# A change to a kernel

A Trainium2 kernel in raw Bass. Each change is traced through the code before it is run; then its result is given, and at the end why.

## The inputs

From the reference program:

~~~python
kernel_name = 'mk_vit_tower_d1_tok_img1024_r4_b172aa'
~~~

The reference program's inputs, by name, type and shape:

~~~text
x: float32 [8, 256, 256, 1]
L0_tok_Wa: float32 [1024, 1]
L0_tok_ba: float32 [1]
L0_tok_Wd1: float32 [3072, 3]
L0_tok_bd1: float32 [3]
L0_tok_Wd2: float32 [12288, 3]
L0_tok_bd2: float32 [3]
L0_tok_Wd3: float32 [49152, 3]
L0_tok_bd3: float32 [3]
L0_attn_A: float32 [64]
L0_attn_Wb: float32 [256, 64]
L0_attn_bb: float32 [64]
L0_attn_Wc: float32 [64, 256]
L0_attn_bc: float32 [256]
L0_attn_Wd: float32 [256, 256]
L0_attn_bd: float32 [256]
L0_attn_Wdelta: float32 [256, 64]
L0_attn_bdelta: float32 [64]
L0_ffn_clip_x: float32 [1]
L0_ffn_clip_down: float32 [1]
L0_ffn_w_gate: float32 [704, 256]
L0_ffn_w_up: float32 [704, 256]
L0_ffn_w_down: float32 [256, 704]
~~~

## The kernel

This version passes the check below. Parts that the changes do not touch are left out, as marked.

~~~python
from contextlib import ExitStack
import concourse.bass as bass
from concourse import mybir
def build_tower(nc, x, dot_weights, mixer_weights, channel_params, row_params, gate_rows, up_rows, down_rows, out):
    fp32, bf16, i16 = mybir.dt.float32, mybir.dt.bfloat16, mybir.dt.int16
    ALU, ACT, AX = mybir.AluOpType, mybir.ActivationFunctionType, mybir.AxisListType
    ABSMAX = bass.bass_isa.ReduceOp.absmax
    P = 128
    IMAGES, T, C, _ = x.shape
    HALVES = 2
    B = IMAGES // HALVES
    S = P // B
    R = T // S
    CH = C // P
    HID = P // 2
    INTER = down_rows.shape[2] - HID
    NT = INTER // P
    REST = INTER - NT * P
    TILES = NT + 1
    BLK = 512
    NBLK = HALVES * P * R // BLK
    TPB = BLK // P
    PAIR = B // 2 * T
    QMAX = 127.0
    EPS = 1e-5
    NW = 10
    A_, V_, H_, D_ = range(4)
    REF_ORDER = (H_, V_, D_)
    with ExitStack() as ctx:
        def sb(name, shape, dt=fp32):
            return ctx.enter_context(nc.sbuf_tensor(name, shape, dt))
        def sem(name):
            return ctx.enter_context(nc.semaphore(name))
# ... lines 34 to 36 left out
            def take(self, shape, dt=fp32, size=4):
                n = 1
                for k in shape[1:]:
                    n *= k
                words = n * size // 4
                v = self.tensor[0:shape[0], self.at:self.at + words]
                self.at += words
                assert self.at <= self.floats
                if dt != fp32:
                    v = v.bitcast(dt)
                names = "abcde"[:len(shape) - 1]
                sizes = dict(zip(names, shape[1:]))
                return v.rearrange(f"p ({' '.join(names)}) -> p {' '.join(names)}", **sizes) if len(names) > 1 else v
            def clear(self):
                self.at = 0
        early = Arena("early", R * C // 4 + R * C // 16 + 2 * HALVES * R * C + 2 * (R * C + R * C // 4 + R * C // 16))
        raw = Arena("raw", 3 * TILES * C * 3 // 2)
        middle = Arena("middle", 5 * HALVES * (R * C // 4 + R * C // 16 + R * C // 64))
        state_mem = Arena("state_mem", (7 * HALVES + 4 + 2 * HALVES) * PAIR)
# ... lines 56 to 129 left out
        wscale = sb("wscale", [P, 3, TILES])
# ... lines 131 to 134 left out
        wg_q = wg_f[:, 0:TILES // 2, :].rearrange("p t c -> p (t c)").bitcast(bf16).rearrange("p (t c) -> p t c", t=TILES)
        wu_q = wu_f[:, 0:TILES // 2, :].rearrange("p t c -> p (t c)").bitcast(bf16).rearrange("p (t c) -> p t c", t=TILES)
        wdn_q = wdn_f[:, 0:CH // 2, :].rearrange("p a i -> p (a i)").bitcast(bf16).rearrange("p (a i) -> p a i", a=CH)
        wqT = sb("wqT", [P, 36, P], bf16)
        diag = sb("diag", [P, CH, P])
        dn_row = sb("dn_row", [P, C])
        out_row = sb("out_row", [P, C])
# ... lines 142 to 145 left out
        xscale = sb("xscale", [P, 1])
        xinv = sb("xinv", [P, 1])
        gscale = sb("gscale", [P, 2, TILES])
        state_mem.clear()
        xq_i = state_mem.take([P, HALVES, R, C], i16, 2)
# ... lines 151 to 157 stand in the diff
        amax = sb("amax", [P, NU // 2])
        amaxg = sb("amaxg", [P, NU // 2])
        amax1 = sb("amax1", [P, 1])
        ascale = sb("ascale", [P, 1])
# ... lines 162 to 170 stand in the diff
        bank = [ctx.enter_context(nc.psum_tensor(f"bank{n}", [P, 512], fp32)) for n in range(8)]
# ... lines 172 to 177 stand in the diff
        gate_in, up_in, down_in = sem("gate_in"), sem("up_in"), sem("down_in")
        consts, pool_seq = sem("consts"), sem("pool_seq")
        ident_ready = sem("ident_ready")
        dve_seq, act_seq = sem("dve_seq"), sem("act_seq")
        bands = [sem(f"bands{n}") for n in range(HALVES)]
        bT_psum = [sem(f"bT_psum{n}") for n in range(HALVES)]
        bT_ready = [sem(f"bT_ready{n}") for n in range(HALVES)]
        dots_done, part_ready, logits_done = sem("dots_done"), sem("part_ready"), sem("logits_done")
        z_ready, ez_ready, wts_ready, v_ready = sem("z_ready"), sem("ez_ready"), sem("wts_ready"), sem("v_ready")
        var_ready, rstd_ready, nmr_ready = sem("var_ready"), sem("rstd_ready"), sem("nmr_ready")
        xn_ready, xn_late_ready, xnT_psum, xnT_ready = sem("xn_ready"), sem("xn_late_ready"), sem("xnT_psum"), sem("xnT_ready")
        proj_done, relu_ready, sp_ready = sem("proj_done"), sem("relu_ready"), sem("sp_ready")
        bbar_ready = sem("bbar_ready")
        alog_ready, edn_ready, eup_ready, hT_ready = sem("alog_ready"), sem("edn_ready"), sem("eup_ready"), sem("hT_ready")
        mix_done, mix_added, bias3_ready = sem("mix_done"), sem("mix_added"), sem("bias3_ready")
        acol_a, acol_b, acol_ready = sem("acol_a"), sem("acol_b"), sem("acol_ready")
        winv_ready, wi_ready, wq_ready = sem("winv_ready"), sem("wi_ready"), sem("wq_ready")
        wqT_psum, wqT_ready = sem("wqT_psum"), sem("wqT_ready")
        diag_ready, dn_psum = sem("diag_ready"), sem("dn_psum")
        clip_e = sem("clip_e")
        xmax_ready, gmax_ready, xinv_ready = sem("xmax_ready"), sem("gmax_ready"), sem("xinv_ready")
        xqi_ready, gscale_ready = sem("xqi_ready"), sem("gscale_ready")
# ... lines 200 to 208 stand in the diff
            def mark(self, instruction):
                self.n += 1
                instruction.then_inc(self.semaphore, 1)
                return self.n
            def wait(self, n):
                self.engine.wait_ge(self.semaphore, n)
            def link(self, instruction):
                self.wait(self.mark(instruction))
        units = []
        for k in range(NBLK):
            units += [(t, k, None) for t in range(NT)]
            if k % 2:
                units.append((NT, k - 1, k))
        unit_of = {}
        for u, (t, k0, k1) in enumerate(units):
            unit_of[t, k0] = u
            if k1 is not None:
                unit_of[t, k1] = u
        UNITS_BY_BLOCK = [sum(1 for _, k0, k1 in units if max(k0, k1 or 0) <= k) for k in range(NBLK)]
        QUANT_ORDER, BLOCK_DONE = [], {}
        for k in range(NBLK):
# ... lines 230 to 237 stand in the diff
            xv = x.rearrange("(h b) (s r) c o -> h (b s) r (c o)", h=HALVES, s=S)
            sp_eng.dma_start(xt[:, 0, 0:R // 2, :], xv[0][:, 0:R // 2, :]).then_inc(x_in[0], 16)
            sp_eng.dma_start(xt[:, 0, R // 2:R, :], xv[0][:, R // 2:R, :]).then_inc(x_in[1], 16)
            sp_eng.dma_start(wT[:, :], dot_weights).then_inc(wT_in, 16)
            sp_eng.dma_start(xt[:, 1, :, :], xv[1]).then_inc(x_in[2], 16)
            sp_eng.dma_start(rows_in[:, :], row_params).then_inc(rows_sem, 16)
            sp_eng.dma_start(cols[:, :], channel_params).then_inc(col_in, 16)
            sp_eng.dma_start(wg_f[:, :, :], gate_rows).then_inc(gate_in, 16)
            sp_eng.dma_start(wu_f[:, :, :], up_rows).then_inc(up_in, 16)
            sp_eng.dma_start(wdn_f[:, :, :], down_rows).then_inc(down_in, 16)
# ... lines 248 to 257 stand in the diff
        def _(pool):
            seq = Steps(pool, pool_seq)
            seq.mark(nc.gpsimd.memset(ident[:, :], 0.0))
            seq.link(nc.gpsimd.memset(ones[:, :], 1.0))
            nc.gpsimd.affine_select(out=ident[:, :], in_=ident[:, :], compare_op=ALU.not_equal, fill=1.0, base=0,
# ... lines 263 to 269 left out
            for level, (lo, hi) in enumerate(((0, 3), (3, 6), (6, NW))):
                for b in range(B):
                    step = seq.mark(nc.gpsimd.affine_select(
                        out=strip_mask[:, lo:hi, :], in_=strip_mask[:, lo:hi, :], compare_op=ALU.not_equal,
                        fill=0.5 ** (level + 1), base=-S * b, pattern=[[0, hi - lo], [-1, S]], channel_multiplier=1))
                    seq.wait(step)
# ... lines 276 to 297 left out
            for k in range(3):
                seq.link(nc.gpsimd.tensor_scalar(bsel[:, k, :], bpart[:, k, :], row_of3[:, k:k + 1], None, ALU.mult))
            seq.link(nc.gpsimd.tensor_tensor(bsel[:, 0, :], bsel[:, 0, :], bsel[:, 1, :], ALU.add))
            nc.gpsimd.tensor_tensor(bias3[:, :], bsel[:, 0, :], bsel[:, 2, :], ALU.add).then_inc(bias3_ready, 1)
            def inverse_std(n):
                norm, half = divmod(n, HALVES)
                pool.wait_ge(var_ready, n + 1)
                nc.gpsimd.tensor_tensor(rstd[:, norm, half, :], var[:, norm, half, :], minus_half[:, :],
                                        ALU.pow).then_inc(rstd_ready, 1)
            for n in range(2 * HALVES):
# ... lines 308 to 318 stand in the diff
        @block.tensor
        def _(pe):
            def transpose(dst, src, eye):
                return nc.tensor.transpose(dst, src, eye)
            pe.wait_ge(ident_ready, 1)
            def bands_transposed(half):
# ... lines 325 to 327 left out
                for n, piece in enumerate(pieces):
# ... lines 329 to 334 left out
                    last = transpose(own(half, n // 4)[:, (n % 4) * P:(n % 4 + 1) * P], piece, ident[:, :])
                    if n % 4 == 3:
                        last.then_inc(bT_psum[half], 1)
# ... lines 338 to 359 left out
            def ffn_weights_transposed():
                for n in range(36):
                    kind, t, c = n // 12, n // 2 % 6, n % 2
                    if n % 12 == 0:
                        pe.wait_ge(wq_ready, kind + 1)
                    if n == 0:
                        pe.wait_ge(mix_added, R // 2)
                    if n == 32:
                        pe.wait_ge(wqT_ready, 1)
# ... lines 369 to 372 left out
                    dst = own(0, n // 8 % 4)[:, :].bitcast(bf16)[:, (n % 8) * P:(n % 8 + 1) * P]
                    last = transpose(dst, src, ident16[:, :])
                    if n % 8 == 7 or n == 35:
                        last.then_inc(wqT_psum, 1)
                pe.wait_ge(diag_ready, 1)
                pe.wait_ge(wqT_ready, 2)
                for c in range(CH):
                    last = nc.tensor.matmul(own(0, 1)[:, c * P:(c + 1) * P], ones[:, :], diag[:, c, :],
                                            start=True, stop=True)
                last.then_inc(dn_psum, 1)
            def xn_transposed(half):
                for g in range(2):
                    for c in range(CH):
                        for i in range(4):
                            r = 4 * g + i
                            pe.wait_ge(xn_ready, half * R + r + 1)
                            last = transpose(own(half, 2 * g + c)[:, i * P:(i + 1) * P],
                                             xn[:, half, r, c * P:(c + 1) * P], ident[:, :])
                        last.then_inc(xnT_psum, 1)
            def projections(half):
# ... lines 393 to 395 left out
                for k, w in enumerate((wdel_t, wb_t)):
                    for pair in range(2):
                        for c in range(CH):
                            last = nc.tensor.matmul(own(half, k)[pair * HID:(pair + 1) * HID, :], w[:, c, :],
                                                    xnT[:, half, c, pair * PAIR:(pair + 1) * PAIR],
                                                    start=(c == 0), stop=(c == CH - 1))
                    last.then_inc(proj_done, 1)
            MIX = [2, 3, 0, 1]
            def mix_direct(half, banks):
                for n in banks:
                    if n == 2:
                        pe.wait_ge(relu_ready, half + 1)
                    if n == 3:
                        pe.wait_ge(bbar_ready, half + 1)
                    for i in range(2):
                        for c in range(CH):
# ... lines 412 to 423 stand in the diff
                        last = nc.tensor.matmul(dst, hv[:, 2 * n + i::R], wc_t[:, :], start=False, stop=True,
                                                skip_group_check=True)
# ... lines 426 to 446 stand in the diff
                            w = wqT[:, 12 * kind + 2 * t + c, :]
                            if k1 is None:
                                last = nc.tensor.matmul(dst[:, :], w, xqT[:, k, c, :], start=(c == 0), stop=(c == CH - 1))
                            else:
# ... lines 451 to 468 stand in the diff
            bands_transposed(1)
            dots(1)
# ... lines 471 to 491 stand in the diff
            seq = Steps(sc, act_seq)
            def coefficients():
                sc.wait_ge(col_in, 16)
                seq.mark(nc.scalar.activation(acol[:, 3:4], cols[:, 0:1], ACT.Relu))
                seq.link(nc.scalar.activation(acol[:, 0:1], cols[:, 0:1], ACT.Abs))
                seq.link(nc.scalar.activation(acol[:, 1:2], acol[:, 0:1], ACT.Exp, scale=-1.0))
                nc.scalar.activation(sig[:, 0, :], cols[:, 3:5], ACT.Exp, scale=-1.0).then_inc(clip_e, 1)
                nc.scalar.activation(acol[:, 2:3], acol[:, 1:2], ACT.Ln, bias=1.0).then_inc(acol_a, 1)
            def bands_out(half, groups):
                for g in groups:
                    sc.wait_ge(bT_psum[half], g + 1)
                    nc.scalar.activation(bandT[:, half, 4 * g:4 * g + 4, :].rearrange("p n q -> p (n q)"),
                                         own(half, g)[:, :], ACT.Copy).then_inc(bT_ready[half], 1)
            def softmax_exp(half):
                sc.wait_ge(z_ready, half + 1)
                nc.scalar.activation(ez[:, half, :], zc[:, half, :], ACT.Exp).then_inc(ez_ready, 1)
            def scale_vertical(half):
                sc.wait_ge(wts_ready, half + 1)
                for n in (2, 1, 0):
                    nc.scalar.activation(vband[n][:, half, :], band[n][:, half, V_, :], ACT.Copy,
                                         scale=wts[:, half, 3 * n + 1:3 * n + 2]).then_inc(v_ready, 1)
            def quantise_weights(kind):
                if kind == 0:
                    sc.wait_ge(winv_ready, 1)
                if kind < 2:
                    for t in range(TILES):
                        last = nc.scalar.activation((wg_i, wu_i)[kind][:, t, :], (wg_f, wu_f)[kind][:, t, :], ACT.Copy,
                                                    scale=winv[:, kind, t:t + 1])
                else:
# ... lines 521 to 534 stand in the diff
                    nc.scalar.activation(xn[:, half, r, :], h[:, half, r, :], ACT.Identity,
                                         bias=nmr[:, norm, half, r:r + 1],
                                         scale=rstd[:, norm, half, r:r + 1]).then_inc(xn_ready, 1)
            def xn_out(half):
                for g in range(2):
                    for c in range(CH):
                        k = 2 * g + c
                        sc.wait_ge(xnT_psum, 4 * half + k + 1)
                        dst = xnT[:, half, c, :].rearrange("p (q r) -> p r q", r=R)[:, 4 * g:4 * g + 4, :]
                        nc.scalar.activation(dst, own(half, k)[:, :].rearrange("p (r q) -> p r q", r=4),
                                             ACT.Copy).then_inc(xnT_ready, 1)
            def softplus(half):
                sc.wait_ge(proj_done, 2 * half + 1)
                step = seq.mark(nc.scalar.activation(za[:, half, :], own(half, 0)[:, :], ACT.Abs, bias=cols[:, 2:3]))
                nc.scalar.activation(relu[:, half, :], own(half, 0)[:, :], ACT.Relu, bias=cols[:, 2:3]).then_inc(relu_ready, 1)
                seq.wait(step)
                seq.link(nc.scalar.activation(za[:, half, :], za[:, half, :], ACT.Exp, scale=-1.0))
                nc.scalar.activation(sp[:, half, :], za[:, half, :], ACT.Ln, bias=1.0).then_inc(sp_ready, 1)
            def decays(half):
                sc.wait_ge(alog_ready, half + 1)
                v = lambda t: t[:, half, :].rearrange("p (a t) -> p a t", t=T)
                nc.scalar.activation(v(edn)[:, :, 1:T], v(alog)[:, :, 0:T - 1], ACT.Exp, scale=-1.0).then_inc(edn_ready, 1)
                nc.scalar.activation(eup[:, half, :], alog[:, half, :], ACT.Exp).then_inc(eup_ready, 1)
            nc.scalar.preload_act_table_set("natural_log_exp_and_others")
# ... lines 559 to 564 left out
            softmax_exp(1)
            scale_vertical(1)
            normalise(0, 0, range(R))
            xn_out(0)
            softplus(0)
# ... lines 570 to 605 stand in the diff
                    nc.scalar.activation(act_i[:, u, :], act[:, u, :], ACT.Copy, scale=ainv[:, :]).then_inc(acti_ready, 1)
        @block.vector
        def _(dve):
            seq = Steps(dve, dve_seq)
            tt, ts, stt = nc.vector.tensor_tensor, nc.vector.tensor_scalar, nc.vector.scalar_tensor_tensor
            def analyse_level(n, half):
                rows, width = R >> n, C >> (n + 1)
                lh = lohi[n]
                if n == 0:
                    src = xt[:, half, :, :]
                    for q in range(2 if half == 0 else 1):
                        dve.wait_ge(x_in[q if half == 0 else 2], 16)
                        rr = slice(q * R // 2, (q + 1) * R // 2) if half == 0 else slice(0, R)
                        tt(lh[:, 0, rr, :], src[:, rr, 0::2], src[:, rr, 1::2], ALU.add)
                        step = seq.mark(tt(lh[:, 1, rr, :], src[:, rr, 0::2], src[:, rr, 1::2], ALU.subtract))
                else:
                    src = band[n - 1][:, half, A_, :].rearrange("p (r c) -> p r c", r=rows)
                    tt(lh[:, 0, :, :], src[:, :, 0::2], src[:, :, 1::2], ALU.add)
                    step = seq.mark(tt(lh[:, 1, :, :], src[:, :, 0::2], src[:, :, 1::2], ALU.subtract))
                seq.wait(step)
                dst = band[n][:, half, :, :].rearrange("p b (r c) -> p b r c", c=width)
                for op, lo in ((ALU.subtract, H_), (ALU.add, A_)):
                    for k in range(2):
                        last = tt(dst[:, lo + k, :, :], lh[:, k, 0::2, :], lh[:, k, 1::2, :], op)
                last.then_inc(bands[half], 1)
                dve.wait_ge(bands[half], n + 1)
            def own_strips(half):
# ... lines 633 to 638 left out
                nc.vector.tensor_reduce(part[:, half, :], picked[:, half, :, :], AX.X, ALU.add).then_inc(part_ready, 1)
            def shifted_logits(half):
# ... lines 641 to 645 left out
                tt(zc[:, half, 0:9].rearrange("p (l j) -> p l j", j=3), l9,
                   top[:, half, :].unsqueeze(2).to_broadcast([P, 3, 3]), ALU.subtract).then_inc(z_ready, 1)
# ... lines 648 to 678 left out
            def variances(norm, half, step):
                k = (slice(None), norm, half)
                st = stats[:, norm, half, :, :]
                seq.wait(step)
                seq.mark(tt(mdif[k[0], norm, half, :], st[:, :, 1], st[:, :, 4], ALU.subtract))
                seq.link(tt(m2[k[0], norm, half, :], st[:, :, 2], st[:, :, 5], ALU.add))
                seq.mark(tt(msum[k[0], norm, half, :], st[:, :, 1], st[:, :, 4], ALU.add))
                seq.link(tt(mdif[k[0], norm, half, :], mdif[k[0], norm, half, :], mdif[k[0], norm, half, :], ALU.mult))
                seq.link(stt(m2[k[0], norm, half, :], mdif[k[0], norm, half, :], C / 4.0, m2[k[0], norm, half, :],
                             ALU.mult, ALU.add))
                ts(var[k[0], norm, half, :], m2[k[0], norm, half, :], 1.0 / C, EPS, ALU.mult, ALU.add).then_inc(var_ready, 1)
# ... lines 690 to 703 left out
            def weight_maxima(kind):
                if kind < 2:
                    dve.wait_ge((gate_in, up_in)[kind], 16)
                    src = (wg_f, wu_f)[kind][:, :, :]
                    dst = wabs[:, kind, :]
                else:
                    dve.wait_ge(down_in, 16)
                    src, dst = wdn_f[:, :, 0:INTER], wabs[:, 2, 0:CH]
                return seq.mark(nc.vector.tensor_reduce(dst, src, AX.X, ALU.max, apply_absolute_value=True))
            def weight_scales(step):
                seq.wait(step)
                for kind, n in ((0, TILES), (1, TILES), (2, CH)):
                    step = seq.mark(ts(wscale[:, kind, 0:n], wabs[:, kind, 0:n], 1.0 / QMAX, None, ALU.mult))
                seq.wait(step)
                for kind, n in ((0, TILES), (1, TILES), (2, CH)):
                    last = nc.vector.reciprocal(winv[:, kind, 0:n], wscale[:, kind, 0:n])
                last.then_inc(winv_ready, 1)
                for c in range(CH):
                    last = ts(diag[:, c, :], ident[:, :], wscale[:, 2, c:c + 1], None, ALU.mult)
                last.then_inc(diag_ready, 1)
            def clamp_weights(kind):
                dve.wait_ge(wi_ready, kind + 1)
                src, dst = ((wg_i, wg_q), (wu_i, wu_q), (wdn_i, wdn_q))[kind]
                ts(dst[:, :, :], src[:, :, :], QMAX, -QMAX - 1.0, ALU.min, ALU.max).then_inc(wq_ready, 1)
            def state_inputs(half):
                dve.wait_ge(sp_ready, half + 1)
                dve.wait_ge(relu_ready, half + 1)
                seq.link(tt(delta[:, :], relu[:, half, :], sp[:, half, :], ALU.add))
                seq.link(nc.vector.tensor_tensor_scan(csum[:, :], restart[:, :], delta[:, :], 0.0,
                                                      ALU.mult, ALU.add))
                seq.link(ts(alog[:, half, :], csum[:, :], acol[:, 4:5], -20.0, ALU.mult, ALU.max))
                ts(alog[:, half, :], alog[:, half, :], 20.0, None, ALU.min).then_inc(alog_ready, 1)
                dve.wait_ge(proj_done, 2 * half + 2)
                stt(bbar[:, half, :], own(half, 1)[:, :], cols[:, 1:2], delta[:, :],
                    ALU.add, ALU.mult).then_inc(bbar_ready, 1)
            def state(half):
                dve.wait_ge(edn_ready, half + 1)
                dve.wait_ge(bbar_ready, half + 1)
                seq.link(tt(bsh[:, :], bbar[:, half, :], edn[:, half, :], ALU.mult))
                seq.link(nc.vector.tensor_tensor_scan(hs[:, :], restart[:, :], bsh[:, :], 0.0,
                                                      ALU.mult, ALU.add))
                dve.wait_ge(eup_ready, half + 1)
# ... lines 746 to 753 stand in the diff
                    dve.wait_ge(mix_added, half * R // 2 + n + 1)
                    for i in range(2):
                        step = moments(1, half, 2 * n + i)
                return step
            def maximum(half, k, rows):
                return nc.vector.tensor_reduce(xmax[:, k:k + 1], xn[:, half, rows, :].rearrange("p r c -> p (r c)"), AX.X,
                                               ALU.max, apply_absolute_value=True)
# ... lines 761 to 774 left out
            for r in range(R):
                step = moments(0, 0, r)
            variances(0, 0, step)
# ... lines 778 to 782 left out
            for r in range(R):
                step = moments(0, 1, r)
            variances(0, 1, step)
            small_coefficients(1)
# ... lines 787 to 808 stand in the diff
                ts(xn[:, 1, r, :], h[:, 1, r, :], rstd[:, 1, 1, r:r + 1], nmr[:, 1, 1, r:r + 1], ALU.mult,
                   ALU.add).then_inc(xn_late_ready, 1)
            dve.wait_ge(xn_late_ready, R // 2)
            maximum(1, 1, slice(R // 2, R)).then_inc(xmax_ready, 1)
            dve.wait_ge(xn_ready, (HALVES + 1) * R + R // 2)
            maximum(1, 2, slice(0, R // 2)).then_inc(xmax_ready, 1)
            dve.wait_ge(gmax_ready, 1)
            seq.link(tt(gmax1[:, :], gmax[:, 0:1], gmax[:, 1:2], ALU.max))
            seq.link(stt(xscale[:, :], gmax1[:, :], gmax[:, 2:3], sig[:, 2, 0:1], ALU.max, ALU.mult))
# ... lines 818 to 841 stand in the diff
            nc.vector.reciprocal(ainv[:, :], ascale[:, :]).then_inc(ainv_ready, 1)
            dve.wait_ge(ainv_ready, 1)
            seq.mark(ts(out_row[:, :], dn_row[:, :], ascale[:, 0:1], None, ALU.mult))
            on_act = 0
            for u in QUANT_ORDER:
                if u in ROUND_ON_DVE:
                    seq.link(ts(act_i[:, u, :], act[:, u, :], ainv[:, 0:1], None, ALU.mult))
# ... lines 849 to 868 stand in the diff
    w3, w2, w1 = (np.asarray(i[f"L0_tok_Wd{k}"]) for k in (3, 2, 1))
    level1 = w3.reshape(3, P, P, 3).transpose(2, 0, 3, 1).reshape(P, -1)
    level2 = w2.reshape(3, 32, P, 3).transpose(2, 0, 3, 1).reshape(P, -1)
    level3 = np.zeros((4, 32, 4, 32), np.float32)
    level3[0, :, 3, :] = np.asarray(i["L0_tok_Wa"]).reshape(32, 32).T
    for k, band in enumerate((2, 1, 3)):
# ... lines 875 to 882 left out
    rows = [np.asarray(i[n]) for n in ("L0_attn_bc", "L0_attn_bd", "L0_tok_bd3", "L0_tok_bd2", "L0_tok_bd1", "L0_tok_ba")]
# ... lines 884 to 905 left out
~~~

## The check

Each version is built for the chip and then run in the instruction-level simulator with its race detector on. The run must end, and the outputs must be finite and agree with the reference within bounds. A version can fail by a data race, a semaphore race, a deadlock, NaN or inf, wrong values, a read of memory that it has not written, or a refusal by the build. The simulator fills memory that was never written with NaN and refuses most reads of bytes that still belong to an earlier tile. The race detector takes semaphore waits and drains, with what follows from them, as order. Queue order serves between TensorE's matmuls and transposes, except in the row-tile case below; on another engine it does not order a compute instruction's write after an earlier compute instruction's read, whatever the distance. It also counts as data races, when nothing orders them, two engines on one PSUM bank and 32-partition quadrant, reads included; two matmuls from different row tiles of one tiling mode into one bank and quadrant; and two Pool instructions in which different Q7 cores both read or both write the same 16 partitions, the cores being counted from each operand's start partition. A wait on an engine's compute instruction covers its earlier compute instructions. Most reads of SBUF or PSUM bytes last written under another tensor's name are refused, padding included.

## Change 1, to the kernel above

~~~diff
--- before.py
+++ after.py
@@ -151,7 +151,7 @@
         xq = state_mem.take([P, HALVES, R, C], bf16, 2)
         xqT = state_mem.take([P, NBLK, CH, BLK], bf16, 2)
         NU = NBLK * NT + NBLK // 2
-        SIL = 3
+        SIL, UPS = 5, 2
         silu = state_mem.take([P, SIL, BLK])
         early.clear()
         act = early.take([P, NU, BLK])
@@ -162,9 +162,11 @@
         ainv = sb("ainv", [P, 1])
         raw.clear()
         act_i = raw.take([P, NU, BLK], i16, 2)
+        up_s = raw.take([P, UPS, BLK])
         middle.clear()
         act_q = middle.take([P, NU, BLK], bf16, 2)
         NPAIR = HALVES * R // 2
+        state_mem.clear()
         scaled = state_mem.take([P, 4, 2 * C])
         early.clear()
         res = early.take([P, NPAIR, 2 * C])
@@ -172,6 +174,10 @@
         OWN = [4, 0]
         def own(half, k):
             return bank[OWN[half] + k]
+        def xq_bank(k, c):
+            n = 6 + c if k == 0 else 6 + (k + 1) % 2
+            at = 0 if k == 0 else c * BLK
+            return bank[n][:, :].bitcast(bf16)[:, at:at + BLK]
         x_in = [sem(f"x_in{n}") for n in range(3)]
         wT_in = sem("wT_in")
         mixer_in, col_in, rows_sem = sem("mixer_in"), sem("col_in"), sem("rows_sem")
@@ -200,9 +206,10 @@
         xq_ready, xqT_psum, xqT_ready = sem("xq_ready"), sem("xqT_psum"), sem("xqT_ready")
         gate_done, up_done, silu_ready, act_ready = sem("gate_done"), sem("up_done"), sem("silu_ready"), sem("act_ready")
         amax_ready, amaxg_ready, ainv_ready = sem("amax_ready"), sem("amaxg_ready"), sem("ainv_ready")
+        xqT0_ready, up_out, pool_act_ready = sem("xqT0_ready"), sem("up_out"), sem("pool_act_ready")
         acti_ready, actq_ready = sem("acti_ready"), sem("actq_ready")
         down_done, scaled_ready, res_ready = sem("down_done"), sem("scaled_ready"), sem("res_ready")
-        last_res_ready, stored = sem("last_res_ready"), sem("stored")
+        dve_res_ready, stored = sem("dve_res_ready"), sem("stored")
         class Steps:
             def __init__(self, engine, semaphore):
                 self.engine, self.semaphore, self.n = engine, semaphore, 0
@@ -230,8 +237,14 @@
             if k % 2 == 0:
                 QUANT_ORDER.append(unit_of[NT, k])
             QUANT_ORDER += [unit_of[t, k] for t in range(NT)]
-            BLOCK_DONE[QUANT_ORDER[-1]] = k
-        ROUND_ON_DVE = QUANT_ORDER[0::3]
+            BLOCK_DONE[k] = len(QUANT_ORDER)
+        ROUND_ON_DVE = QUANT_ORDER[0:6:2] + QUANT_ORDER[6::3]
+        POOL_PAIRS = (0, 2, 4)
+        POOL_UNITS = range(1, len(units) - 3, 3)
+        def pool_units(n):
+            return sum(1 for u in range(n) if u in POOL_UNITS)
+        def dve_units(n):
+            return n - pool_units(n)
         block = ctx.enter_context(nc.Block())
         @block.sync
         def _(sp_eng):
@@ -248,10 +261,10 @@
             sp_eng.dma_start(mixer_w[:, :], mixer_weights).then_inc(mixer_in, 16)
             ov = out.rearrange("(h b) (s q r) c -> h q (b s) (r c)", h=HALVES, s=S, r=2)
             for n in range(NPAIR):
-                if n < NPAIR - 1:
-                    sp_eng.wait_ge(res_ready, n + 1)
+                if n in POOL_PAIRS:
+                    sp_eng.wait_ge(res_ready, POOL_PAIRS.index(n) + 1)
                 else:
-                    sp_eng.wait_ge(last_res_ready, 1)
+                    sp_eng.wait_ge(dve_res_ready, n + 1 - sum(1 for m in POOL_PAIRS if m < n))
                 sp_eng.dma_start(ov[n // (R // 2)][n % (R // 2)], res[:, n, :]).then_inc(stored, 16)
             sp_eng.wait_ge(stored, 16 * NPAIR)
         @block.gpsimd
@@ -308,11 +321,16 @@
                 inverse_std(n)
             pool.wait_ge(xmax_ready, 3)
             nc.gpsimd.partition_all_reduce(gmax[:, :], xmax[:, :], P, ABSMAX).then_inc(gmax_ready, 1)
+            for m, u in enumerate(POOL_UNITS):
+                pool.wait_ge(silu_ready, u + 1)
+                pool.wait_ge(up_out, m + 1)
+                nc.gpsimd.tensor_tensor(act[:, u, :], up_s[:, m % UPS, :], silu[:, u % SIL, :],
+                                        ALU.mult).then_inc(pool_act_ready, 1)
             pool.wait_ge(amax_ready, NU // 2)
             nc.gpsimd.partition_all_reduce(amaxg[:, :], amax[:, :], P, ABSMAX).then_inc(amaxg_ready, 1)
-            for n in range(NPAIR - 1):
+            for n in POOL_PAIRS:
                 half, g = divmod(n, R // 2)
-                pool.wait_ge(scaled_ready, n + 1)
+                pool.wait_ge(scaled_ready, POOL_PAIRS.index(n) + 1)
                 nc.gpsimd.tensor_tensor(res[:, n, :], scaled[:, n % 4, :],
                                         h[:, half, 2 * g:2 * g + 2, :].rearrange("p r c -> p (r c)"),
                                         ALU.add).then_inc(res_ready, 1)
@@ -412,12 +430,12 @@
                             nc.tensor.matmul(own(half, MIX[n])[:, i * C:(i + 1) * C], xnT[:, half, c, 2 * n + i::R],
                                              wd_t[:, c, :], start=(i == 0 and c == 0), stop=False,
                                              skip_group_check=True)
-            def mix_state(half):
+            def mix_state(half, banks):
                 if half == 0:
                     pe.wait_ge(bias3_ready, 1)
                 pe.wait_ge(hT_ready, 2 * half + 2)
                 hv = hT[:, half, :, :].rearrange("p a t -> p (a t)")
-                for n in range(R // 2):
+                for n in banks:
                     for i in range(2):
                         dst = own(half, MIX[n])[:, i * C:(i + 1) * C]
                         nc.tensor.matmul(dst, ones3[:, :], bias3[:, :], start=False, stop=False, skip_group_check=True)
@@ -426,21 +444,31 @@
                     last.then_inc(mix_done, 1)
             def xq_transposed(k):
                 pe.wait_ge(xq_ready, k + 1)
-                if k >= 2:
-                    pe.wait_ge(xqT_ready, k - 1)
-                dst = bank[6 + k % 2][:, :].bitcast(bf16)
+                if k == 0:
+                    pe.wait_ge(wqT_ready, 6)
+                if k % 2:
+                    pe.wait_ge(xqT_ready, (k + 1) // 2)
                 for c in range(CH):
+                    dst = xq_bank(k, c)
                     for i in range(TPB):
                         half, r = divmod(k * TPB + i, R)
-                        last = transpose(dst[:, (c * TPB + i) * P:(c * TPB + i + 1) * P],
+                        last = transpose(dst[:, i * P:(i + 1) * P],
                                          xq[:, half, r, c * P:(c + 1) * P], ident16[:, :])
-                last.then_inc(xqT_psum, 1)
+                    if c == CH - 1 or k == 0:
+                        last.then_inc(xqT_psum, 1)
             def gate_up(u):
                 t, k0, k1 = units[u]
                 pe.wait_ge(xqT_ready, max(k0, k1 or 0) + 1)
+                if k0 == 0:
+                    pe.wait_ge(xqT0_ready, 1)
                 for kind, done in ((0, gate_done), (1, up_done)):
                     if u >= 3:
-                        pe.wait_ge((silu_ready, act_ready)[kind], u - 2)
+                        if kind == 0:
+                            pe.wait_ge(silu_ready, u - 2)
+                        elif u - 3 in POOL_UNITS:
+                            pe.wait_ge(up_out, pool_units(u - 2))
+                        else:
+                            pe.wait_ge(act_ready, dve_units(u - 2))
                     dst = bank[2 * (u % 3) + kind]
                     for n, k in enumerate((k0,) if k1 is None else (k0, k1)):
                         for c in range(CH):
@@ -451,18 +479,29 @@
                                 last = nc.tensor.matmul(dst[n * REST:(n + 1) * REST, :], w[:, 0:REST],
                                                         xqT[:, k, c, :], start=(c == 0), stop=(c == CH - 1))
                     last.then_inc(done, 1)
+            wdT = wqT[:, 24:36, :].rearrange("p (t c) n -> p t (c n)", c=CH)
+            def down_tile(n, i, t, start, stop):
+                k = 2 * n // TPB
+                q = (2 * n + i) % TPB
+                rows = slice(0, P) if t < NT else slice((k % 2) * REST, (k % 2 + 1) * REST)
+                return nc.tensor.matmul(bank[n][:, i * C:(i + 1) * C],
+                                        act_q[rows, unit_of[t, k], q * P:(q + 1) * P], wdT[rows, t, :],
+                                        start=start, stop=stop, skip_group_check=True)
+            def down_first_block():
+                for m, t in enumerate((NT, *range(NT))):
+                    pe.wait_ge(actq_ready, m + 1)
+                    for n in range(TPB // 2):
+                        for i in range(2):
+                            last = down_tile(n, i, t, start=(m == 0 and i == 0), stop=(m == NT))
+                        if m == NT:
+                            last.then_inc(down_done, 1)
             def down(n):
-                k = 2 * n // TPB
-                pe.wait_ge(actq_ready, k + 1)
-                wdT = wqT[:, 24:36, :].rearrange("p (t c) n -> p t (c n)", c=CH)
+                pe.wait_ge(actq_ready, BLOCK_DONE[2 * n // TPB])
                 for i in range(2):
-                    q = (2 * n + i) % TPB
                     for t in range(TILES):
-                        rows = slice(0, P) if t < NT else slice((k % 2) * REST, (k % 2 + 1) * REST)
-                        last = nc.tensor.matmul(bank[n][:, i * C:(i + 1) * C],
-                                                act_q[rows, unit_of[t, k], q * P:(q + 1) * P], wdT[rows, t, :],
-                                                start=(t == 0), stop=(t == TILES - 1))
-                last.then_inc(down_done, 1)
+                        last = down_tile(n, i, t, start=(t == 0), stop=(t == NT))
+                    if i == 1 or n == NPAIR - 1:
+                        last.then_inc(down_done, 1)
             bands_transposed(0)
             dots(0)
             logits(0)
@@ -471,21 +510,24 @@
             logits(1)
             xn_transposed(0)
             projections(0)
-            mix_direct(0, (0, 1))
+            mix_direct(0, (0, 1, 2))
             xn_transposed(1)
             projections(1)
-            mix_direct(0, (2, 3))
-            mix_state(0)
-            mix_direct(1, (0, 1, 2, 3))
+            mix_direct(0, (3,))
+            mix_state(0, range(R // 2))
+            for n in range(R // 2):
+                mix_direct(1, (n,))
+                mix_state(1, (n,))
             ffn_weights_transposed()
-            mix_state(1)
             xq_transposed(0)
             for k in range(NBLK):
-                if k + 1 < NBLK:
-                    xq_transposed(k + 1)
-                for u in range(UNITS_BY_BLOCK[k - 1] if k else 0, UNITS_BY_BLOCK[k]):
+                first = UNITS_BY_BLOCK[k - 1] if k else 0
+                for u in range(first, UNITS_BY_BLOCK[k]):
+                    if u == first + 2 and k + 1 < NBLK:
+                        xq_transposed(k + 1)
                     gate_up(u)
-            for n in range(NPAIR):
+            down_first_block()
+            for n in range(TPB // 2, NPAIR):
                 down(n)
         @block.scalar
         def _(sc):
@@ -521,14 +563,15 @@
                     for c in range(CH):
                         last = nc.scalar.activation(wdn_i[:, c, :], wdn_f[:, c, :], ACT.Copy, scale=winv[:, 2, c:c + 1])
                 last.then_inc(wi_ready, 1)
-            def ffn_weights_out():
-                for g in range(5):
+            def ffn_weights_out(groups):
+                for g in groups:
                     n = min(8, 36 - 8 * g)
                     sc.wait_ge(wqT_psum, g + 1)
                     nc.scalar.activation(wqT[:, 8 * g:8 * g + n, :].rearrange("p n q -> p (n q)"),
                                          own(0, g % 4)[:, :].bitcast(bf16)[:, 0:n * P], ACT.Copy).then_inc(wqT_ready, 1)
-                sc.wait_ge(dn_psum, 1)
-                nc.scalar.activation(dn_row[:, :], own(0, 1)[:, 0:C], ACT.Copy).then_inc(wqT_ready, 1)
+                if 4 in groups:
+                    sc.wait_ge(dn_psum, 1)
+                    nc.scalar.activation(dn_row[:, :], own(0, 1)[:, 0:C], ACT.Copy).then_inc(wqT_ready, 1)
             def normalise(norm, half, rows):
                 sc.wait_ge(nmr_ready, norm * HALVES + half + 1)
                 for r in rows:
@@ -570,36 +613,51 @@
             normalise(0, 1, range(R))
             decays(0)
             xn_out(1)
-            for kind in range(3):
-                quantise_weights(kind)
             softplus(1)
+            quantise_weights(0)
             decays(1)
-            ffn_weights_out()
+            quantise_weights(1)
+            quantise_weights(2)
             normalise(1, 0, range(R))
+            ffn_weights_out(range(3))
             normalise(1, 1, range(R // 2))
+            ffn_weights_out(range(3, 5))
+            nc.scalar.preload_act_table_set("silu_and_others")
             def xq_out(k):
-                sc.wait_ge(xqT_psum, k + 1)
+                sc.wait_ge(xqT_psum, k + 2)
                 nc.scalar.activation(xqT[:, k, :, :].rearrange("p c t -> p (c t)"),
-                                     bank[6 + k % 2][:, :].bitcast(bf16), ACT.Copy).then_inc(xqT_ready, 1)
+                                     bank[6 + (k + 1) % 2][:, :].bitcast(bf16), ACT.Copy).then_inc(xqT_ready, 1)
             def round_input(k):
                 half, g = divmod(k, R // TPB)
                 rows = slice(g * TPB, (g + 1) * TPB)
                 nc.scalar.activation(xq_i[:, half, rows, :], xn[:, half, rows, :], ACT.Copy,
                                      scale=xinv[:, :]).then_inc(xqi_ready, 1)
             sc.wait_ge(xinv_ready, 1)
-            for k in range(1, NBLK):
-                round_input(k)
-                if k < 3:
-                    xq_out(k - 1)
+            round_input(1)
+            sc.wait_ge(xqT_psum, 1)
+            nc.scalar.activation(xqT[:, 0, 0, :], xq_bank(0, 0), ACT.Copy).then_inc(xqT_ready, 1)
             sc.wait_ge(gscale_ready, 1)
             for u, (t, k0, k1) in enumerate(units):
-                if u in UNITS_BY_BLOCK[0:2]:
-                    xq_out(2 + UNITS_BY_BLOCK.index(u))
+                if u in (3, 6):
+                    round_input(2 + (u == 6))
+                for k in range(1, NBLK):
+                    if u == (UNITS_BY_BLOCK[k - 2] if k > 1 else 0) + 2:
+                        xq_out(k)
                 sc.wait_ge(gate_done, u + 1)
                 if u >= SIL:
-                    sc.wait_ge(act_ready, u - SIL + 1)
+                    if u - SIL in POOL_UNITS:
+                        sc.wait_ge(pool_act_ready, pool_units(u - SIL + 1))
+                    else:
+                        sc.wait_ge(act_ready, dve_units(u - SIL + 1))
                 nc.scalar.activation(silu[:, u % SIL, :], bank[2 * (u % 3)][:, :], ACT.Silu,
                                      scale=gscale[:, 0, t:t + 1]).then_inc(silu_ready, 1)
+                if u in POOL_UNITS:
+                    sc.wait_ge(up_done, u + 1)
+                    m = pool_units(u)
+                    if m >= UPS:
+                        sc.wait_ge(pool_act_ready, m - UPS + 1)
+                    nc.scalar.activation(up_s[:, m % UPS, :], bank[2 * (u % 3) + 1][:, :], ACT.Copy,
+                                         scale=gscale[:, 1, t:t + 1]).then_inc(up_out, 1)
             sc.wait_ge(ainv_ready, 1)
             for u in QUANT_ORDER:
                 if u not in ROUND_ON_DVE:
@@ -746,8 +804,8 @@
                 for pair in range(2):
                     p = slice(pair * HID, (pair + 1) * HID)
                     tt(hT[p, half, pair, :], eup[p, half, :], hs[p, :], ALU.mult).then_inc(hT_ready, 1)
-            def add_mix(half):
-                for n in range(R // 2):
+            def add_mix(half, pairs):
+                for n in pairs:
                     dve.wait_ge(mix_done, half * R // 2 + n + 1)
                     rows = h[:, half, 2 * n:2 * n + 2, :].rearrange("p r c -> p (r c)")
                     tt(rows, own(half, (2, 3, 0, 1)[n])[:, :], rows, ALU.add).then_inc(mix_added, 1)
@@ -787,22 +845,23 @@
             step = weight_maxima(0)
             centre(0, 1)
             state_inputs(0)
-            for kind in (1, 2):
-                step = weight_maxima(kind)
-            weight_scales(step)
+            weight_maxima(1)
             state(0)
+            weight_scales(weight_maxima(2))
+            state_inputs(1)
             clamp_weights(0)
+            add_mix(0, (0, 1))
+            state(1)
+            step = add_mix(0, (2, 3))
+            variances(1, 0, step)
             clamp_weights(1)
-            step = add_mix(0)
-            variances(1, 0, step)
-            state_inputs(1)
             clamp_weights(2)
+            add_mix(1, (0, 1))
             centre(1, 0)
-            state(1)
+            step = add_mix(1, (2, 3))
+            variances(1, 1, step)
             dve.wait_ge(xn_ready, (HALVES + 1) * R)
             maximum(0, 0, slice(0, R)).then_inc(xmax_ready, 1)
-            step = add_mix(1)
-            variances(1, 1, step)
             centre(1, 1)
             dve.wait_ge(nmr_ready, 4)
             for r in range(R // 2, R):
@@ -818,24 +877,36 @@
             nc.vector.reciprocal(xinv[:, :], xscale[:, :]).then_inc(xinv_ready, 1)
             dve.wait_ge(xinv_ready, 1)
             seq.link(ts(xq_i[:, 0, 0:TPB, :], xn[:, 0, 0:TPB, :], xinv[:, 0:1], None, ALU.mult))
-            for k in range(NBLK):
+            def clamp_input(k):
                 half, g = divmod(k, R // TPB)
                 rows = slice(g * TPB, (g + 1) * TPB)
                 if k:
                     dve.wait_ge(xqi_ready, k)
                 ts(xq[:, half, rows, :], xq_i[:, half, rows, :], QMAX, -QMAX - 1.0, ALU.min, ALU.max).then_inc(xq_ready, 1)
-                if k == 0:
-                    ts(gscale[:, :, :], wscale[:, 0:2, :], xscale[:, 0:1], None, ALU.mult).then_inc(gscale_ready, 1)
-                    dve.wait_ge(gscale_ready, 1)
+            clamp_input(0)
+            ts(gscale[:, :, :], wscale[:, 0:2, :], xscale[:, 0:1], None, ALU.mult).then_inc(gscale_ready, 1)
+            clamp_input(1)
+            dve.wait_ge(xqT_psum, 2)
+            nc.vector.tensor_copy(xqT[:, 0, 1, :], xq_bank(0, 1)).then_inc(xqT0_ready, 1)
+            dve.wait_ge(gscale_ready, 1)
+            def pair_maximum(m):
+                dve.wait_ge(act_ready, dve_units(2 * m + 2))
+                if pool_units(2 * m + 2):
+                    dve.wait_ge(pool_act_ready, pool_units(2 * m + 2))
+                nc.vector.tensor_reduce(amax[:, m:m + 1], act[:, 2 * m:2 * m + 2, :].rearrange("p a t -> p (a t)"),
+                                        AX.X, ALU.max, apply_absolute_value=True).then_inc(amax_ready, 1)
             for u, (t, k0, k1) in enumerate(units):
-                dve.wait_ge(silu_ready, u + 1)
-                dve.wait_ge(up_done, u + 1)
-                stt(act[:, u, :], bank[2 * (u % 3) + 1][:, :], gscale[:, 1, t:t + 1], silu[:, u % SIL, :],
-                    ALU.mult, ALU.mult).then_inc(act_ready, 1)
-                if u % 2:
-                    dve.wait_ge(act_ready, u + 1)
-                    nc.vector.tensor_reduce(amax[:, u // 2:u // 2 + 1], act[:, u - 1:u + 1, :].rearrange("p a t -> p (a t)"),
-                                            AX.X, ALU.max, apply_absolute_value=True).then_inc(amax_ready, 1)
+                if u not in POOL_UNITS:
+                    dve.wait_ge(silu_ready, u + 1)
+                    dve.wait_ge(up_done, u + 1)
+                    stt(act[:, u, :], bank[2 * (u % 3) + 1][:, :], gscale[:, 1, t:t + 1], silu[:, u % SIL, :],
+                        ALU.mult, ALU.mult).then_inc(act_ready, 1)
+                if u in (5, 8):
+                    clamp_input(2 + (u == 8))
+                if u % 2 == 0 and u >= 4:
+                    pair_maximum(u // 2 - 2)
+            for m in (NU // 2 - 2, NU // 2 - 1):
+                pair_maximum(m)
             dve.wait_ge(amaxg_ready, 1)
             seq.link(nc.vector.tensor_reduce(amax1[:, :], amaxg[:, :], AX.X, ALU.max))
             seq.link(tt(ascale[:, :], amax1[:, :], sig[:, 2, 1:2], ALU.mult))
@@ -849,20 +920,30 @@
                 else:
                     on_act += 1
                     dve.wait_ge(acti_ready, on_act)
-                last = ts(act_q[:, u, :], act_i[:, u, :], QMAX, -QMAX - 1.0, ALU.min, ALU.max)
-                if u in BLOCK_DONE:
-                    last.then_inc(actq_ready, 1)
+                ts(act_q[:, u, :], act_i[:, u, :], QMAX, -QMAX - 1.0, ALU.min, ALU.max).then_inc(actq_ready, 1)
+            def residual(n, first, tiles):
+                half, g = divmod(n, R // 2)
+                cut = slice(first * C, (first + tiles) * C)
+                rows = h[:, half, 2 * g:2 * g + 2, :].rearrange("p r c -> p (r c)")[:, cut]
+                step = tt(scaled[:, n % 4, cut].rearrange("p (i c) -> p i c", i=tiles),
+                          bank[n][:, cut].rearrange("p (i c) -> p i c", i=tiles),
+                          out_row[:, :].unsqueeze(1).to_broadcast([P, tiles, C]), ALU.mult)
+                if n in POOL_PAIRS:
+                    step.then_inc(scaled_ready, 1)
+                else:
+                    seq.link(step)
+                    step = tt(res[:, n, cut], scaled[:, n % 4, cut], rows, ALU.add)
+                    if first + tiles == 2:
+                        step.then_inc(dve_res_ready, 1)
             for n in range(NPAIR):
                 dve.wait_ge(down_done, n + 1)
-                half, g = divmod(n, R // 2)
-                if n >= 4:
-                    dve.wait_ge(res_ready, n - 3)
-                tt(scaled[:, n % 4, :].rearrange("p (i c) -> p i c", i=2),
-                   bank[n][:, :].rearrange("p (i c) -> p i c", i=2),
-                   out_row[:, :].unsqueeze(1).to_broadcast([P, 2, C]), ALU.mult).then_inc(scaled_ready, 1)
-            dve.wait_ge(scaled_ready, NPAIR)
-            tt(res[:, NPAIR - 1, :], scaled[:, (NPAIR - 1) % 4, :],
-               h[:, HALVES - 1, R - 2:R, :].rearrange("p r c -> p (r c)"), ALU.add).then_inc(last_res_ready, 1)
+                if n >= 4 and n - 4 in POOL_PAIRS:
+                    dve.wait_ge(res_ready, POOL_PAIRS.index(n - 4) + 1)
+                if n < NPAIR - 1:
+                    residual(n, 0, 2)
+            residual(NPAIR - 1, 0, 1)
+            dve.wait_ge(down_done, NPAIR + 1)
+            residual(NPAIR - 1, 1, 1)
 def laid_out(i):
     import numpy as np
     P, C, HID = 128, 256, 64
~~~

### Trace

1. Hunks in order.
- `SIL` 3→5, `UPS` 2; `up_s` taken in `raw`; `scaled` moved to the start of `state_mem`.
- `xq_bank` (banks 6, 7); new semaphores `xqT0_ready`, `up_out`, `pool_act_ready`, `dve_res_ready`.
- `BLOCK_DONE` becomes a count; `POOL_PAIRS`, `POOL_UNITS`.
- Store waits split by pair.
- Pool multiplies some units and adds pairs 0, 2, 4.
- PE: `mix_state(banks)`, `xq_transposed`, `gate_up` waits, `down_first_block`, `down` increments, call order.
- ACT: split `ffn_weights_out`, order, `xq_out`, `up_s` copies.
- DVE: order, `clamp_input`, `pair_maximum`, per-unit `actq_ready`, `residual`.

2. Sizes. C=256, CH=2, TILES=6, R=8, NBLK=4, TPB=4, NPAIR=8, NU=22, PAIR=512. `UNITS_BY_BLOCK`=[5,11,16,22]. `POOL_UNITS`=1,4,7,10,13,16. `QUANT_ORDER`=10,0..4,5..9,21,11..15,16..20, so `BLOCK_DONE`=6,11,17,22.

3. Arenas. `state_mem` holds 22·512=11264 words; three 2048-word buffers plus 2560 for `silu` use 8704. `raw` holds 6912; `act_i` 5632 plus `up_s` 1024 is 6656. Both asserts hold. `scaled` overlays `xq_i`; its last reader `clamp_input(3)` precedes several `seq.link` waits on DVE before the first `residual`. `up_s` is first written after `up_done`, which follows PE's `wait_ge(wqT_ready, 6)`, so the weight transposes have been read out.

4. Can the reordered middle deadlock? `mix_state(1,(0,))` needs `hT_ready` 4 from `state(1)`, which needs `decays(1)`. ACT reaches that after `quantise_weights(0)`, whose `winv_ready` comes from `weight_scales`, ahead of `state_inputs(1)` on DVE. `normalise(1,0)` needs `centre(1,0)`, behind `add_mix(1,(0,1))`, needing `mix_done` 6, which PE gives before `ffn_weights_transposed`. PE's wait `wqT_ready` 1 at n=32 is met by `ffn_weights_out(range(3))`. `centre(1,1)` waits only on `xn_ready` 24 from `normalise(1,0)`. No cycle appears.

5. Mix banks. `mix_direct(0,(0,1,2))` writes `own(0,0)` for n=2 after `relu_ready` 1, which covers both ACT reads of that bank. For half 1 the order is banks 2, 3, 0, 1, one `mix_done` each; DVE reads a bank while PE writes a different one. The waits at the head of `projections` are left out.

6. Input transposes. `xqT_psum` counts 1, 2 for k=0, then 3, 4, 5; `xq_out(k)` waits k+2. Block 0 writes bank 6 then 7, both released by `wqT_ready` 6. ACT reads bank 6 at count 1 while PE writes bank 7; DVE reads bank 7 at count 2. k=1 rewrites bank 6 after `xqT_ready` 1. k=2 rewrites bank 7 before u=7; `pe.wait_ge(xqT0_ready, 1)` in `gate_up(0)` already covers DVE's read. k=3 rewrites bank 6 after `xqT_ready` 2, which is `xq_out(1)`. Each overwrite has its reader's increment before it.

7. Progress of blocks. `xq_transposed(2)` at u=7 needs `clamp_input(2)`, after DVE's u=5, needing `round_input(2)` at ACT's u=3. `xq_transposed(3)` at u=13 needs `clamp_input(3)` after u=8 and `round_input(3)` at u=6. All producers lie at lower units. Whether `xn` shares `early` with `act` is decided in lines left out.

8. Unit loop. u=1: ACT reads banks 2 and 3; Pool reads `up_s[0]` and `silu[1]`, both SBUF, so legal. u=4: PE waits `up_out` ≥ `pool_units(2)`=1 before rewriting bank 3. u=3: `act_ready` ≥ `dve_units(1)`=1 frees bank 1. u=6: `silu` slot 1 waits `pool_act_ready` 1. u=7: m=2 reuses `up_s[0]` after `pool_act_ready` 1. u=19: waits `up_out` 6, the total. u=21: slot 1 waits `pool_act_ready` 6. `pair_maximum` runs m=0..8 at u=4..20, then 9 and 10: eleven increments, matching `NU // 2`. For m=10 it waits `act_ready` 16 and `pool_act_ready` 6, both totals.

9. `down_first_block`. Tile order NT,0..4 matches `QUANT_ORDER` 10,0..4, so `actq_ready` m+1 names the right unit. Only the first matmul per bank has `start`; the i=1 columns find their bits clear and overwrite, then accumulate. The Trainium skill, PSUM — Partial Sum Buffer, gives this as a working idiom for disjoint columns. Only rows 0:REST form a partial row tile here, as k=0. `down_done` reaches 1 and 2 after each bank's last matmul. Banks 0 and 1 were freed through the chain `amax_ready`, `ainv_ready`, `actq_ready`.

10. `down(n)` for n=2..6 increments once, after i=1, giving 3..7; DVE's `wait_ge(down_done, n + 1)` then reads a finished bank. For n=7 the condition `if i == 1 or n == NPAIR - 1` increments after i=0 (count 8) and after i=1 (count 9).

11. Is bank 7 shared between two engines? DVE waits `down_done` 8, then `residual(7, 0, 1)` reads `bank[7][:, 0:256]` on all 128 partitions. PE follows the count-8 matmul with six matmuls into `bank[7][:, 256:512]`; `down` holds one wait, `actq_ready` 22, placed before i=0. Nothing makes those matmuls wait for the read, and `dve.wait_ge(down_done, NPAIR + 1)` stands after the read. The Trainium skill, PSUM — Partial Sum Buffer, states that two engines on one bank and quadrant collide even on disjoint columns, and the check counts that as a data race. The pair is unordered on every schedule.

12. Remaining tail. Slot reuse of `scaled`: n=4 waits `res_ready` 1, n=6 waits 2; n=5 and n=7 overwrite slots 1 and 3, whose DVE reads are covered by the `seq.link(step)` of n=3 and n=5. `res` overlays `act`, whose ACT reads were all waited through `acti_ready` before the first `residual`. Store waits give `dve_res_ready` 1,2,3,4,5 for n=1,3,5,6,7 and `res_ready` 1,2,3 for 0,2,4, equal to the increments. These counts close.

13. Weighing. Space, counts and accumulation flags close, and no wait cycle was found. The one fault shown by printed lines is step 11, certain regardless of timing: VectorE reading bank 7 against TensorE writing its second half. The forecast is a data race by PSUM bank conflict near the end of the run.

Verdict before the run: it fails with a data race (chance of passing: 6 in 100).

### Result

The version failed with a data race.

~~~text
PsumBankConflict: PSUM bank conflict (core 0): DVE READ(bank7) and the earlier PE WRITE(bank7) both use PSUM bank 7, partitions 0-31, and nothing orders them: the earlier instruction is PE instruction #441 and engine DVE is only synchronized with PE instructions through #436.
Prior Instruction I-827 :  PE Matmult out=[dt.float32@bank7_set+256:[[512, 128], [1, 256]]] in=[dt.bfloat16@wqT_set+4096:[[4608, 128], [1, 256]], dt.bfloat16@middle_set+10624:[[13440, 128], [1, 128]]] start_tensor_calc=False stop_tensor_calc=False tile_size=(128, 128) tile_position=(0, 0) 
Current Instruction I-1598 : DVE TensorTensor wait:S[down_done]>=8 out=[dt.float32@state_mem_set+1536:[[11264, 128], [1, 256]]] in=[dt.float32@bank7_set:[[512, 128], [1, 256]], dt.float32@out_row_set:[[256, 128], [1, 256]]] op=AluOpType.mult  update:S[dve_seq]++1
~~~

## Trying a fix

Step 11 found this: I-1598, the DVE read in `residual(7, 0, 1)`, is ordered only through PE #436 by `down_done` ≥ 8, while I-827, PE #441, writes `bank7` from column 256. The second half needs another bank, released by its reader; bank 0 keeps the early first half.

~~~diff
--- before.py
+++ after.py
@@ -485,5 +485,5 @@
                 q = (2 * n + i) % TPB
                 rows = slice(0, P) if t < NT else slice((k % 2) * REST, (k % 2 + 1) * REST)
-                return nc.tensor.matmul(bank[n][:, i * C:(i + 1) * C],
+                return nc.tensor.matmul(bank[0 if n == NPAIR - 1 and i == 1 else n][:, i * C:(i + 1) * C],
                                         act_q[rows, unit_of[t, k], q * P:(q + 1) * P], wdT[rows, t, :],
                                         start=start, stop=stop, skip_group_check=True)
@@ -499,4 +499,6 @@
                 pe.wait_ge(actq_ready, BLOCK_DONE[2 * n // TPB])
                 for i in range(2):
+                    if n == NPAIR - 1 and i == 1:
+                        pe.wait_ge(scaled_ready, 1)
                     for t in range(TILES):
                         last = down_tile(n, i, t, start=(t == 0), stop=(t == NT))
@@ -927,5 +929,5 @@
                 rows = h[:, half, 2 * g:2 * g + 2, :].rearrange("p r c -> p (r c)")[:, cut]
                 step = tt(scaled[:, n % 4, cut].rearrange("p (i c) -> p i c", i=tiles),
-                          bank[n][:, cut].rearrange("p (i c) -> p i c", i=tiles),
+                          bank[0 if first else n][:, cut].rearrange("p (i c) -> p i c", i=tiles),
                           out_row[:, :].unsqueeze(1).to_broadcast([P, tiles, C]), ALU.mult)
                 if n in POOL_PAIRS:
~~~

`scaled_ready` 1 follows DVE's only tail read of bank 0 and, through `down_done` 1, the first block's row-tile matmuls there, so PE may rewrite it. `residual(0, 0, 2)` precedes the last pair, so no wait cycle arises. `down_done` still ends at 9, and both sides name columns 256:512 of bank 0. The remaining risk is a tail fault that the early stop hid; the recounted slots and store waits make that unlikely. Chance of passing: 91 in 100.

The patched version passed the check.

The passing run confirms that bank 0, released by `scaled_ready` 1, cures the fault; the patched version was not run on a chip. The split last pair stays. "The second half needs another bank" is too strong: one `down_done` increment after both halves, with DVE's wait for `NPAIR + 1` removed, would also do, giving up the overlap. "DVE's only tail read of bank 0" holds before the patch; `residual(NPAIR - 1, 1, 1)` now reads it too. The patch adds one PE wait, on a read of bank 0 that comes earlier in the tail.

## Why change 1 failed

The rule comes from the check and from the Trainium skill, PSUM — Partial Sum Buffer: two engines on one bank and quadrant collide even at disjoint columns. Before the change `down` incremented `down_done` once, after both halves, so DVE read a finished bank. A chip would be harmed too: by the same page, an overlap in time raises `PSUM_COLLISION` and mostly gives the reader wrong data (not run).

The trace in hindsight. Step 11 decided it, on the counts of step 10. One sentence of step 4 does not hold: `centre(1,1)` is said to wait only on `xn_ready` 24, but that wait is a DVE line ahead of `maximum(0, 0, ...)`, the body of `centre` is left out, and the DVE read of `rstd[:, 1, 1, r:r + 1]` that follows must also be ordered after Pool's `inverse_std`, likely by a wait on `rstd_ready` in left-out lines. The step's conclusion, no cycle, stands, since the patched version keeps this order and passes. Step 5 (the waits at the head of `projections`) and step 7 (whether `xn` shares `early` with `act`) rested on left-out lines. The patched version leaves both places unchanged, so neither hides a fault that the check reports. The trace named no second fault, and the run showed none.

To carry over. When a change adds an earlier increment so that a reader can start on part of a PSUM tile, check whether TensorE still writes the rest of that bank and quadrant afterwards without waiting for that read; disjoint columns do not separate the two engines.
